# Per-group step order of the cross-attention phase: scores, maxima, side jobs and the value matmuls

A Trainium2 kernel in raw Bass, reviewed for correctness before it was run.

## The reference

~~~python
import numpy as np
import jax
import jax.numpy as jnp
def _softmax(x, axis=-1):
    return jax.nn.softmax(x, axis=axis)
def _gelu(x):
    return jax.nn.gelu(x, approximate=True)
def _silu(x):
    return jax.nn.silu(x)
def _sigmoid(x):
    return jax.nn.sigmoid(x)
def _layernorm(x, axis=-1, eps=1e-05):
    m = jnp.mean(x, axis=axis, keepdims=True)
    v = jnp.var(x, axis=axis, keepdims=True)
    return (x - m) / jnp.sqrt(v + eps)
def _scatter_add(tgt, idx, src, axis=0):
    return tgt.at[idx].add(src)
def _segment_sum(src, seg, n):
    return jax.ops.segment_sum(src, seg, n)
kernel_name = 'mk_xattn_ffn_d1_seqx_r4_f78b94'
def setup_inputs(seed: int=0):
    np.random.seed(seed)
    _w = jnp.asarray
    def _rec_inputs():
        import jax
        import jax.numpy as jnp
        _rk = jax.random.key(seed)
        x = 7.22e-05 + 1 * jax.random.normal(jax.random.fold_in(_rk, 1), (4, 512, 256), jnp.float32)
        _lenS = 512 - jax.random.randint(jax.random.fold_in(_rk, 7), (4,), 0, max(1, 512 // 4) + 1, jnp.int32)
        _lenS2 = 1024 - jax.random.randint(jax.random.fold_in(_rk, 8), (4,), 0, max(1, 1024 // 4) + 1, jnp.int32)
        _ctx_1024P = jax.random.normal(jax.random.fold_in(_rk, 11), (4, 16, 256), jnp.float32)
        _ctx_1024c = jax.random.dirichlet(jax.random.fold_in(_rk, 511), 0.3 * jnp.ones((16,), jnp.float32), (4, 1024))
        _ctx_1024t = jnp.einsum('bsk,bkd->bsd', _ctx_1024c, _ctx_1024P)
        _ctx_1024t = _ctx_1024t * jax.lax.rsqrt(jnp.mean(jnp.square(_ctx_1024t)) + 1e-12) * 0.953939
        ctx_1024 = 4.13588e-05 + 0.999923 * (_ctx_1024t + 0.3 * jax.random.normal(jax.random.fold_in(_rk, 611), (4, 1024, 256), jnp.float32))
        _validS = jnp.arange(512)[None, :] < _lenS[:, None]
        _validS2 = jnp.arange(1024)[None, :] < _lenS2[:, None]
        _causal = jnp.tril(jnp.ones((512, 512), dtype=bool))
        mask_BxS2_ik0 = jnp.where(jnp.broadcast_to(_validS2[:, :], (4, 1024)), 0, 1).astype(jnp.int32)
        return (x, ctx_1024, mask_BxS2_ik0)
    x, ctx_1024, mask_BxS2_ik0 = _rec_inputs()
    def _L0_xattn_setup():
        import jax, jax.numpy as jnp
        import numpy as np
        B, S, D, H = (4, 512, 256, 16)
        DK = D // H
        def _rope(x):
            s, d = (x.shape[-2], x.shape[-1])
            inv_freq = 1.0 / 10000.0 ** (jnp.arange(0, d, 2, dtype=jnp.float32) / d)
            angles = jnp.arange(s, dtype=jnp.float32)[:, None] * inv_freq[None, :]
            ang = jnp.repeat(angles, 2, axis=-1)
            cos, sin = (jnp.cos(ang), jnp.sin(ang))
            xp = x.reshape(*x.shape[:-1], d // 2, 2)
            rot = jnp.stack((-xp[..., 1], xp[..., 0]), axis=-1).reshape(x.shape)
            return x * cos + rot * sin
        key = jax.random.key(seed)
        ks = jax.random.split(key, 8)
        scale = 1.0 / np.sqrt(D)
        return {'q': jax.random.normal(ks[0], (B, S, D), dtype=jnp.float32), 'k': jax.random.normal(ks[1], (B, S, D), dtype=jnp.float32), 'v': jax.random.normal(ks[2], (B, S, D), dtype=jnp.float32), 'mask': jax.random.randint(ks[3], (B, S), 0, 2, dtype=jnp.int32), 'w_q': jax.random.normal(ks[4], (D, D), dtype=jnp.float32) * scale, 'w_k': jax.random.normal(ks[5], (D, D), dtype=jnp.float32) * scale, 'w_v': jax.random.normal(ks[6], (D, D), dtype=jnp.float32) * scale, 'w_o': jax.random.normal(ks[7], (D, D), dtype=jnp.float32) * scale}
    _L0_xattn_all = _L0_xattn_setup()
    _L0_xattn_in = {k: v for k, v in _L0_xattn_all.items() if k in ('w_q', 'w_k', 'w_v', 'w_o')}
    del _L0_xattn_all
    def _L0_ffn_setup():
        import jax, jax.numpy as jnp
        import numpy as np
        EPS = 1e-05
        NUM_HEADS = 16
        NUM_KV_HEADS = 4
        NUM_EXPERTS = 8
        TOP_K = 2
        def _layernorm(x, w, b):
            mu = jnp.mean(x, axis=-1, keepdims=True)
            var = jnp.mean((x - mu) ** 2, axis=-1, keepdims=True)
            return (x - mu) * jax.lax.rsqrt(var + EPS) * w + b
        key = jax.random.key(seed)
        ks = jax.random.split(key, 8)
        S, B, H = (256, 4, 256)
        F = 512
        hd = H // NUM_HEADS
        qkv_out = (NUM_HEADS + 2 * NUM_KV_HEADS) * hd
        w_scale = 0.02
        return {'hidden_states': jax.random.normal(ks[0], (S, B, H), jnp.float32), 'ln1_weight': jnp.ones((H,), jnp.float32), 'ln1_bias': jnp.zeros((H,), jnp.float32), 'ln2_weight': jnp.ones((H,), jnp.float32), 'ln2_bias': jnp.zeros((H,), jnp.float32), 'qkv_weight': jax.random.normal(ks[1], (qkv_out, H), jnp.float32) * w_scale, 'proj_weight': jax.random.normal(ks[2], (H, H), jnp.float32) * w_scale, 'router_weight': jax.random.normal(ks[3], (NUM_EXPERTS, H), jnp.float32) * w_scale, 'moe_w1': jax.random.normal(ks[4], (NUM_EXPERTS, H, F), jnp.float32) * w_scale, 'moe_w2': jax.random.normal(ks[5], (NUM_EXPERTS, F, H), jnp.float32) * w_scale}
    _L0_ffn_all = _L0_ffn_setup()
    _L0_ffn_in = {k: v for k, v in _L0_ffn_all.items() if k in ('ln1_weight', 'ln1_bias', 'ln2_weight', 'ln2_bias', 'qkv_weight', 'proj_weight', 'router_weight', 'moe_w1', 'moe_w2')}
    del _L0_ffn_all
    return {'x': x, 'ctx_1024': ctx_1024, 'mask_BxS2_ik0': mask_BxS2_ik0, 'L0_xattn_w_q': _L0_xattn_in['w_q'], 'L0_xattn_w_k': _L0_xattn_in['w_k'], 'L0_xattn_w_v': _L0_xattn_in['w_v'], 'L0_xattn_w_o': _L0_xattn_in['w_o'], 'L0_ffn_ln1_weight': _L0_ffn_in['ln1_weight'], 'L0_ffn_ln1_bias': _L0_ffn_in['ln1_bias'], 'L0_ffn_ln2_weight': _L0_ffn_in['ln2_weight'], 'L0_ffn_ln2_bias': _L0_ffn_in['ln2_bias'], 'L0_ffn_qkv_weight': _L0_ffn_in['qkv_weight'], 'L0_ffn_proj_weight': _L0_ffn_in['proj_weight'], 'L0_ffn_router_weight': _L0_ffn_in['router_weight'], 'L0_ffn_moe_w1': _L0_ffn_in['moe_w1'], 'L0_ffn_moe_w2': _L0_ffn_in['moe_w2']}
def reference(x, ctx_1024, mask_BxS2_ik0, L0_xattn_w_q, L0_xattn_w_k, L0_xattn_w_v, L0_xattn_w_o, L0_ffn_ln1_weight, L0_ffn_ln1_bias, L0_ffn_ln2_weight, L0_ffn_ln2_bias, L0_ffn_qkv_weight, L0_ffn_proj_weight, L0_ffn_router_weight, L0_ffn_moe_w1, L0_ffn_moe_w2):
    import jax
    import jax.numpy as jnp
    def _L0_xattn_ref(q, k, v, mask, w_q, w_k, w_v, w_o):
        import jax, jax.numpy as jnp
        import numpy as np
        B, S, D, H = (4, 512, 256, 16)
        DK = D // H
        def _rope(x):
            s, d = (x.shape[-2], x.shape[-1])
            inv_freq = 1.0 / 10000.0 ** (jnp.arange(0, d, 2, dtype=jnp.float32) / d)
            angles = jnp.arange(s, dtype=jnp.float32)[:, None] * inv_freq[None, :]
            ang = jnp.repeat(angles, 2, axis=-1)
            cos, sin = (jnp.cos(ang), jnp.sin(ang))
            xp = x.reshape(*x.shape[:-1], d // 2, 2)
            rot = jnp.stack((-xp[..., 1], xp[..., 0]), axis=-1).reshape(x.shape)
            return x * cos + rot * sin
        def split_heads(x):
            b, s, _ = x.shape
            return x.reshape(b, s, H, DK).transpose(0, 2, 1, 3)
        query = split_heads(q @ w_q.T)
        key_ = split_heads(k @ w_k.T)
        value = split_heads(v @ w_v.T)
        query = _rope(query)
        key_ = _rope(key_)
        scores = jnp.einsum('bhqd,bhkd->bhqk', query, key_) / np.sqrt(DK)
        scores = jnp.where(mask[:, None, None, :] == 0, -10000.0, scores)
        attn = jax.nn.softmax(scores, axis=-1)
        x = jnp.einsum('bhqk,bhkd->bhqd', attn, value)
        x = x.transpose(0, 2, 1, 3).reshape(q.shape[0], -1, H * DK)
        return x @ w_o.T
    def _L0_ffn_ref(hidden_states, ln1_weight, ln1_bias, ln2_weight, ln2_bias, qkv_weight, proj_weight, router_weight, moe_w1, moe_w2):
        import jax, jax.numpy as jnp
        import numpy as np
        EPS = 1e-05
        NUM_HEADS = 16
        NUM_KV_HEADS = 4
        NUM_EXPERTS = 8
        TOP_K = 2
        def _layernorm(x, w, b):
            mu = jnp.mean(x, axis=-1, keepdims=True)
            var = jnp.mean((x - mu) ** 2, axis=-1, keepdims=True)
            return (x - mu) * jax.lax.rsqrt(var + EPS) * w + b
        S, B, H = hidden_states.shape
        hd = H // NUM_HEADS
        rep = NUM_HEADS // NUM_KV_HEADS
        scale = 1.0 / hd ** 0.5
        ln1_out = _layernorm(hidden_states, ln1_weight, ln1_bias)
        qkv = jnp.einsum('sbh,oh->sbo', ln1_out, qkv_weight)
        q = qkv[..., :NUM_HEADS * hd].reshape(S, B, NUM_HEADS, hd)
        k = qkv[..., NUM_HEADS * hd:(NUM_HEADS + NUM_KV_HEADS) * hd].reshape(S, B, NUM_KV_HEADS, hd)
        v = qkv[..., (NUM_HEADS + NUM_KV_HEADS) * hd:].reshape(S, B, NUM_KV_HEADS, hd)
        k = jnp.repeat(k, rep, axis=2)
        v = jnp.repeat(v, rep, axis=2)
        scores = jnp.einsum('sbhd,tbhd->bhst', q, k) * scale
        causal = jnp.tril(jnp.ones((S, S), bool))
        scores = jnp.where(causal, scores, jnp.finfo(scores.dtype).min)
        probs = jax.nn.softmax(scores, axis=-1)
        attn = jnp.einsum('bhst,tbhd->sbhd', probs, v).reshape(S, B, H)
        proj_out = jnp.einsum('sbh,oh->sbo', attn, proj_weight)
        hidden_after_attn = hidden_states + proj_out
        ln2_out = _layernorm(hidden_after_attn, ln2_weight, ln2_bias)
        x = ln2_out.reshape(-1, H)
        logits = jnp.einsum('th,eh->te', x, router_weight)
        gate = jax.nn.softmax(logits, axis=-1)
        top_probs, top_idx = jax.lax.top_k(gate, TOP_K)
        h_mid = jax.nn.gelu(jnp.einsum('th,ehf->etf', x, moe_w1))
        expert_out = jnp.einsum('etf,efh->eth', h_mid, moe_w2)
        e_ids = jnp.arange(NUM_EXPERTS)[:, None, None]
        weights = jnp.sum(jnp.where(top_idx[None] == e_ids, top_probs[None], 0.0), axis=-1)
        moe_out = jnp.einsum('eth,et->th', expert_out, weights).reshape(S, B, H)
        return hidden_after_attn + moe_out
    x = x + _L0_xattn_ref(_layernorm(x, axis=-1), ctx_1024, ctx_1024, mask_BxS2_ik0, L0_xattn_w_q, L0_xattn_w_k, L0_xattn_w_v, L0_xattn_w_o)
    x = x + _L0_ffn_ref(_layernorm(x, axis=-1), L0_ffn_ln1_weight, L0_ffn_ln1_bias, L0_ffn_ln2_weight, L0_ffn_ln2_bias, L0_ffn_qkv_weight, L0_ffn_proj_weight, L0_ffn_router_weight, L0_ffn_moe_w1, L0_ffn_moe_w2)
    return x
_drawn_inputs = setup_inputs
def setup_inputs(seed=0):
    import zlib
    import numpy as np
    out = dict(_drawn_inputs(seed))
    spreads = {'L0_ffn_ln1_weight': (1.0, 0.6),
     'L0_ffn_ln1_bias': (0.0, 0.8),
     'L0_ffn_ln2_weight': (1.0, 0.6),
     'L0_ffn_ln2_bias': (0.0, 0.8)}
    factors = {'L0_ffn_router_weight': 6.762, 'L0_ffn_moe_w1': 6.035, 'L0_ffn_moe_w2': 5.846}
    for name, (base, spread) in spreads.items():
        noise = np.random.default_rng([zlib.crc32(name.encode()), seed]).standard_normal(out[name].shape)
        drawn = base * np.exp(spread * noise) if base else spread * noise
        out[name] = jnp.asarray(drawn.astype(out[name].dtype))
    for name, factor in factors.items():
        out[name] = (out[name] * factor).astype(out[name].dtype)
    return out
~~~

## The kernel before

This version passed the check below.

Parts that the change does not touch are left out, as marked.

~~~python
import numpy as np
import collections
import concourse.bass as bass
from concourse import mybir
from contextlib import ExitStack
F32 = mybir.dt.float32
F32R = mybir.dt.float32r
BF16 = mybir.dt.bfloat16
I32 = mybir.dt.int32
U32 = mybir.dt.uint32
ALU = mybir.AluOpType
ACT = mybir.ActivationFunctionType
AX = mybir.AxisListType
P = 128
B, SQ, SK, D = 4, 512, 1024, 256
H, DK = 16, 16
KC = D // P
QT, KT = SQ // P, SK // P
NT = B * QT
EPS = 1e-5
MASKED = -10000.0
PAIRS = 4
UNITS = 2 * B
QUADS = 2 * UNITS
GROUPS = QUADS * KT
R_MASK = 3 * DK
R_MAX = R_MASK + 1
R_ALL = R_MAX + 2
HALF = 64
def lead(quad):
    return 3 + 0.25 * max(quad - 5, 0)
GROUP_COST = 2.3
JOB_COST = {"q": 1.4, "k": 1.4, "v": 1.4, "oP": 1.4, "xT": 1.0, "oT": 1.0, "out": 0.5}
AHEAD = 4
def attention_order():
    def maxes(quad):
        return [("max", quad, hp, qt, kh) for hp in range(2) for qt in range(QT) for kh in range(2)] + [("nm", quad), ("mxt", quad)]
    before = [("rate", 0), ("xn", 0), ("w", "q"), ("c", 0, 1), ("w", "k"), ("mask", 0), ("xT", 0), ("k", 0, 1, 0), ("k", 0, 1, 1), ("rope", 0, 1), ("c", 0, 0),
              ("q", 0, 0), ("q", 0, 1), ("rope", 0, 2), ("k", 0, 0, 0), ("k", 0, 0, 1), ("rope", 0, 0), ("w", "v"), ("w", "o")]
    before += [("v", 0, g, n) for g in range(2) for n in range(2)]
    before += [("rate", 1), ("c", 1, 0), ("k", 1, 0, 0), ("k", 1, 0, 1), ("rope", 1, 0), ("c", 1, 1)] + maxes(0)
    before += [*maxes(1)[:2], ("k", 1, 1, 0), *maxes(1)[2:AHEAD], ("k", 1, 1, 1), ("rope", 1, 1)]
    timed = []
    for t in range(1, B):
        g = 32 * (t - 1)
        timed += [(g + 5.8, ("xn", t)), (g + 7, ("xT", t)), (g + 8.5, ("q", t, 0)), (g + 10, ("q", t, 1)), (g + 10, ("rope", t, 2))]
        timed += [(g + x, ("v", t, n // 2, n % 2)) for n, x in enumerate((11.5, 13.5, 15, 16.5))]
    for t in range(2, B):
        g = 32 * (t - 2)
        timed += [(g + 14.5, ("c", t, 0)), (g + 17.5, ("c", t, 1))]
        timed += [(g + x, ("k", t, n // 2, n % 2)) for n, x in enumerate((18.5, 21, 23.5, 26))] + [(g + 21, ("rope", t, 0)), (g + 26, ("rope", t, 1))]
    for quad in range(QUADS - 1):
        timed.append((8 * quad + 9.3, ("out", quad)))
    timed += [(GROUPS - 12.8, ("oT0", B - 1)), (GROUPS - 9.5, ("oP0", B - 1))]
    for b in range(B - 1):
        g = 32 * b + 32
        timed += [(g + 2.2, ("oT", b)), (g + 3.5, ("oP", b, 0)), (g + 5.5, ("oP", b, 1))]
    lengths = [GROUP_COST + sum(JOB_COST.get(j[0], 0) for t, j in timed if int(t) == g) for g in range(GROUPS)]
    begins = [sum(lengths[:g]) for g in range(GROUPS + 1)]
    def when(g):
        return begins[int(g)] + (g - int(g)) * lengths[int(g)]
    def place(time):
        g = next(g for g in range(GROUPS) if begins[g + 1] > time)
        return g + (time - begins[g]) / lengths[g]
    for quad in range(1, QUADS):
        first, last = when(max(8 * (quad - 1) - lead(quad - 1), 0)), when(8 * quad - lead(quad))
        todo = maxes(quad)[AHEAD if quad == 1 else 0:]
        timed += [(place(first + (last - first) * n / (len(todo) - 1)), j) for n, j in enumerate(todo[:-1])] + [(place(last) + 0.6, todo[-1])]
    timed.sort(key=lambda x: x[0])
    late = 1 + max(int(t) for t, j in timed if j[0] in ("max", "nm", "mxt"))
    def steps_of(g):
        here = [j for t, j in timed if int(t) == g]
        tops, rest = [[j for j in here if (j[0] == "max") == is_max] for is_max in (True, False)]
        if g >= late:
            return [("job", ("pair", g)), ("score", 4 * g + 2), ("score", 4 * g + 3), ("weigh", g - 1)] + [("job", j) for j in rest]
        steps = [("score", 4 * g)] + [("job", j) for j in tops[:1]] + [("score", 4 * g + 1)] + [("weigh", g - 1)] * (g > 0)
        steps += [("score", 4 * g + 2)] + [("job", j) for j in tops[1:2]] + [("score", 4 * g + 3)]
        return steps + [("job", j) for j in tops[2:] + rest]
    steps = [steps_of(g) for g in range(GROUPS)]
    after = [("moments", 0), ("warm", GROUPS), ("out", QUADS - 1), ("warm", GROUPS + 1), ("oT1", B - 1), ("warm", GROUPS + 2), ("oP1", B - 1, 0), ("tile0", 0), ("oP1", B - 1, 1), ("warm", GROUPS + 3)]
    after += [("root0", 0), ("again0", 0), ("root0", 1), ("rates0", 0)]
    order = before + [j for now in steps for what, j in now if what in ("job", "finish")] + after
    index = {j: n for n, j in enumerate(order)}
    assert len(index) == len(order)
    for b in range(1, B):
        assert index[("xT", b)] < index[("out", 4 * (b - 1))]
        assert b < 2 or index[("oT", b - 2)] < index[("xn", b)] and index[("oP", b - 2, 1)] < index[("xT", b)]
        assert index[("q", b, 1)] < index.get(("oT", b - 1), len(order))
        assert all(index[("v", b - 1, g, 1)] < index[("c", b, g)] for g in range(2))
    return order, index, before, steps, after
SEAM = {GROUPS: 4, GROUPS + 1: 7, GROUPS + 2: 4, GROUPS + 3: 8}
FILL = 684
FILL_AT = range(5, 62)
def cross_attention(nc, ctx, io, xt, wide, narrow, values, ident, mv1, rates, split_dram, list_dram):
    order, index, before, group_steps, after = attention_order()
    def sb(name, shape, dt=F32):
        return ctx.enter_context(nc.sbuf_tensor(name, shape, dt))
    def sem(name):
        return ctx.enter_context(nc.semaphore(name))
    rate1, rate2, shift1, shift2 = rates
    w_hi = {w: sb(f"w{w}_hi", [P, KC, D], F32R) for w in "qkvo"}
    w_lo = {w: sb(f"w{w}_lo", [P, KC, D], F32R) for w in "qkvo"}
    tab = sb("tab", [P, 2, 2, 512])
    mask_i = sb("mask_i", [B * KT, P], I32)
    mask_s = sb("mask_s", [B * KT, P])
    keep = [sb(f"keep{i}", [P, 512]) for i in range(2)]
    stats = sb("stats", [P, NT, 6])
    mv = sb("mv", [P, NT, 2])
    varc = sb("varc", [P, NT])
    std = sb("std", [P, NT])
    rstd = sb("rstd", [P, NT])
    xT_hi = sb("xT_hi", [P, KC, SQ], F32R)
    xT_lo = sb("xT_lo", [P, KC, SQ], F32R)
    craw = sb("craw", [P, KC, 512])
    c_hi = [sb(f"c_hi{i}", [P, KC, 512], F32R) for i in range(2)]
    c_lo = [sb(f"c_lo{i}", [P, KC, 512], F32R) for i in range(2)]
    turn_a = [sb(f"turn_a{i}", [P, 2, 512]) for i in range(2)]
    turn_b = [sb(f"turn_b{i}", [P, 2, 512]) for i in range(2)]
    qst = [sb(f"qst{i}", [P, PAIRS, SQ], F32R) for i in range(3)]
    kst = [sb(f"kst{i}", [P, PAIRS, SK], F32R) for i in range(3)]
    mx = [sb(f"mx{i}", [P, QT, 2, 2, 2]) for i in range(2)]
    nm = sb("nm", [P, QT, 2, 2])
    mh = [sb(f"mh{i}", [P, QT, 2, 2, 2], F32R) for i in range(2)]
    mxp, tiny = sb("mxp", [8, SQ]), sb("tiny", [P, 1])
    vaug = [sb(f"vaug{i}", [P, KT, H, DK + 1]) for i in range(2)]
    NP = 8
    probs = sb("probs", [P, NP, SQ])
    wraw = {w: probs[:, n, :].rearrange("p (k d) -> p k d", k=KC) for n, w in enumerate("qkvo")}
    turn_a.append(probs[:, 4:6, :])
    turn_b.append(probs[:, 6:8, :])
    outT = sb("outT", [P, SQ])
    ones = outT[0:2, :]
    rec = sb("rec", [P, 16])
    attn = sb("attn", [P, QT, D])
    xn = attn
    aT_hi, aT_lo = xT_hi, xT_lo
    q_dram = nc.dram_tensor("q_pieces", [B, 3, 2, P, SQ], F32, kind="Internal").ap()
    k_dram = nc.dram_tensor("k_pieces", [B, R_MAX, H, SK], F32, kind="Internal").ap()
    x_in = [sem(f"x_in{b}") for b in range(B)]
    w_in = {w: sem(f"w{w}_in") for w in "qkvo"}
    ident_in, mask_in = sem("ident_in"), sem("mask_in")
    tab_in = [sem(f"tab_in{i}") for i in range(2)]
    c_in, first_in, quad_in = sem("c_in"), sem("first_in"), sem("quad_in")
    ones_set, ones_in, mask_set = sem("ones_set"), sem("ones_in"), sem("mask_set")
    shut_out = [sem(f"shut_out{b}") for b in range(B)]
    keep_in = [sem(f"keep_in{i}") for i in range(2)]
    stack_in = [sem(f"stack_in{i}") for i in range(3)]
    split_in, split_out = [[sem(f"split_{n}{i}") for i in range(3)] for n in ("in", "out")]
    maxrow_in = [sem(f"maxrow_in{i}") for i in range(2)]
    turned_out = [sem(f"turned_out{i}") for i in range(3)]
    values_prepared, filled = sem("values_prepared"), sem("filled")
    var_set, std_set = sem("var_set"), sem("std_set")
    dve_step, pool_step = sem("dve_step"), sem("pool_step")
    pe_done, dve_done, act_done, pool_done = sem("pe_done"), sem("dve_done"), sem("act_done"), sem("pool_done")
    score_ready, exp_done, pv_done, outT_set = sem("score_ready"), sem("exp_done"), sem("pv_done"), sem("outT_set")
    BY_DVE = {("rope", 0, 2), ("rope", 0, 0)}
    def turned_by_dve(j):
        return ("rope", j[1], 2 if j[0] == "q" else j[2]) in BY_DVE
    def on_pe(j):
        return j[0] in ("xT", "q", "k", "v", "max", "mxt", "out", "oT", "oT0", "oT1", "oP", "oP0", "oP1", "warm")
    def on_act(j):
        return j[0] in ("w", "xT", "v", "mxt", "oT", "oT0", "oT1", "root0") or (j[0] in ("q", "k") and not turned_by_dve(j))
    def lo_by_pool(j):
        return j[0] == "c" and j[1] > 0 or j in (("w", "v"), ("w", "o"))
    def on_dve(j):
        return j[0] in ("xn", "xT", "max", "nm", "out", "oT", "oT0", "oT1", "oP", "oP1", "moments", "tile0", "again0", "rates0") or j in (("c", 0, 0), ("c", 0, 1)) or j in BY_DVE or (j[0] in ("q", "k") and turned_by_dve(j)) or (j[0] == "w" and not lo_by_pool(j))
    def on_pool(j):
        return lo_by_pool(j) or (j[0] == "rope" and j not in BY_DVE)
    def counted(mine):
        n, out = 0, {}
        for j in order:
            if mine(j):
                n += 1
                out[j] = n
        return out
    pe_no, act_no, dve_no, pool_no = counted(on_pe), counted(on_act), counted(on_dve), counted(on_pool)
    def in_ring(j):
        return j[0] in ("q", "k", "v", "mxt", "score")
    ring = [j for j in before if in_ring(j)]
    for now in group_steps:
        ring += [("score", j) if what == "score" else j for what, j in now if what == "score" or what in ("begin", "job") and in_ring(j)]
    ring_no = {j: n for n, j in enumerate(ring)}
    wide_slot, wide_before, held = {}, {}, None
    for j in order:
        if j[0] == "pair" or on_pe(j) and not in_ring(j) and j[0] != "warm":
            if j[0] == "oP1":
                wide_slot[j], wide_before[j] = held, None
                continue
            n = len(wide_slot) % 2 if held is None else 1 - held
            wide_slot[j] = n
            wide_before[j] = next((i for i in reversed(list(wide_slot)[:-1]) if wide_slot[i] == n), None)
            if j[0] == "oP0":
                held = n
    def by_pe(j):
        return pe_done, pe_no[j]
    def by_act(j):
        return act_done, act_no[j]
    def by_dve(j):
        return dve_done, dve_no[j]
    def by_pool(j):
        return pool_done, pool_no[j]
    def by_splitter(j):
        return by_pool(j) if lo_by_pool(j) else by_dve(j)
    def by_turner(j):
        return by_dve(j) if j in BY_DVE else by_pool(j)
    def turned(j):
        return {"oT0": slice(0, 1), "oT1": slice(1, KC)}.get(j[0], slice(0, KC))
    def slot_of(j):
        return narrow[ring_no[j] % 3][:, :] if in_ring(j) else wide[wide_slot[j]]
    def emptied(j):
        if j[0] == "score":
            return exp_done, j[1] + 1
        if j[0] == "pair":
            return exp_done, 4 * j[1] + 2
        return by_act(j) if in_ring(j) and not (j[0] in ("q", "k") and turned_by_dve(j)) else by_dve(j)
    def slot_emptied(j):
        if in_ring(j):
            return emptied(ring[ring_no[j] - 3]) if ring_no[j] >= 3 else None
        return emptied(wide_before[j]) if wide_before[j] else None
    def score_bank(n):
        return wide[wide_slot["pair", n // 4]][:, n % 4, :] if ("pair", n // 4) in wide_slot and n % 4 < 2 else narrow[ring_no["score", n] % 3][:, :]
    def last_before(j, kinds):
        return next((i for i in reversed(order[:index[j]]) if i[0] in kinds), None)
    blocks = [j for j in order if j[0] == "rope"]
    in_sets = [j for j in blocks if j != ("rope", 0, 2)]
    def set_of(b, part):
        return 2 if (b, part) == (0, 2) else in_sets.index(("rope", b, part)) % 2
    def sets_stored(j):
        i = set_of(*j[1:])
        return turned_out[i], 48 * (1 if i == 2 else in_sets.index(j) // 2 + 1)
    def set_before(j):
        return in_sets[in_sets.index(j) - 2] if j in in_sets[2:] else None
    c_blocks = [(j[1], j[2]) for j in order if j[0] == "c" and j[1:] != (0, 0)]
    k_blocks = [j for j in blocks if j[2] < 2]
    def kept(j):
        n = k_blocks.index(j)
        return keep_in[n % 2], 16 * (n // 2 + 1)
    block = ctx.enter_context(nc.Block())
    @block.sync
    def _(sp):
        def load_x(b):
            sp.dma_start(xt[:, QT * b:QT * b + QT, :],
                         io["x"][SQ * b:SQ * b + SQ, :].rearrange("(t p) d -> p t d", p=P)).then_inc(x_in[b], 16)
        def load_context(b, g):
            n = c_blocks.index((b, g))
            if n > 0:
                sp.wait_ge(*by_splitter(("c", *c_blocks[n - 1])))
            sp.dma_start(craw[:, :, :], io["ctxT"][:, SK * b + 512 * g:SK * b + 512 * g + 512].rearrange("(k p) t -> p k t", p=P)).then_inc(c_in, 16)
        def load_keep(b, g):
            n = k_blocks.index(("rope", b, g))
            if n >= 2:
                sp.wait_ge(*by_turner(k_blocks[n - 2]))
            sp.dma_start(keep[n % 2][:, :].bitcast(I32), io["mask"].rearrange("(b k) p -> b (k p)", b=B)[b:b + 1, 512 * g:512 * g + 512].to_broadcast([P, 512])).then_inc(keep_in[n % 2], 16)
        def store_turned(b, part):
            sp.wait_ge(*by_turner(("rope", b, part)))
            i = set_of(b, part)
            for n, src in enumerate((turn_a, turn_a, turn_b) if part == 2 else (turn_a, turn_b, turn_a)):
                if part == 2:
                    dst = q_dram[b, n].rearrange("e p t -> p e t")
                else:
                    dst = k_dram[b, DK * n:DK * n + DK, :, 512 * part:512 * part + 512].rearrange("(e d) h t -> (d h) e t", e=2)
                sp.dma_start(dst, src[i][:, :, :]).then_inc(turned_out[i], 16)
        def stored(b, part):
            sp.wait_ge(*sets_stored(("rope", b, part)))
        def landed(u, heads):
            return quad_in if u == 0 and heads.start == 0 else stack_in[u % 3]
        def freed(u):
            if u >= 3:
                sp.wait_ge(score_ready, 64 * (u - 2))
        def load_queries(u, heads=slice(0, PAIRS)):
            b, c = divmod(u, 2)
            freed(u)
            stored(b, 2)
            q = q_dram[b].rearrange("a e (d c i h) t -> c i (a e d) h t", c=2, i=2, h=PAIRS)[c]
            for i in range(2):
                sp.dma_start(qst[u % 3][HALF * i:HALF * i + R_MASK, heads, :].bitcast(F32), q[i][:, heads, :]).then_inc(landed(u, heads), 16)
        def load_keys(u, heads=slice(0, PAIRS), parts=(0, 1)):
            b, c = divmod(u, 2)
# ... lines 279 to 379 left out
    def _(pool):
        steps = [0]
        def step(ins):
            steps[0] += 1
            ins.then_inc(pool_step, 1)
        def settle():
            pool.wait_ge(pool_step, steps[0])
        nc.gpsimd.memset(ones, 1.0).then_inc(ones_set, 1)
        pool.wait_ge(ones_set, 1)
# ... lines 389 to 445 left out
    def _(act):
# ... lines 447 to 453 left out
        def fill(i):
            a, z = FILL * i, min(FILL * i + FILL, ROWS // P * WIDE)
            act.dma_start(list_dram.rearrange("(p a) c -> p (a c)", p=P)[:, a:z].bitcast(F32),
                          io["w1"].rearrange("e d f -> (e d f)").rearrange("(p n) -> p n", p=P)[:, 0:z - a]).then_inc(filled, 16)
        def job(j):
            kind = j[0]
            if kind == "rate":
# ... lines 461 to 515 left out
        for j in before:
            job(j)
        act.wait_ge(ident_in, 16)
        nc.scalar.activation(tiny[:, :], ident[:, 0:1], ACT.Exp)
# ... lines 520 to 523 left out
        for g, now in enumerate(group_steps):
            if g in FILL_AT:
                fill(FILL_AT.index(g))
            for what, j in now:
                if what == "score":
                    exponential(j)
                elif what == "weigh" and j % 8 == 7:
                    take_out(j // 8)
                elif what == "job" and j[0] == "pair":
                    exponential_of_pair(g)
                elif what in ("job", "finish"):
                    job(j)
        take_out(QUADS - 1)
        nc.scalar.activation(tiny[:, :], ident[:, 0:1], ACT.Sqrt)
        for j in after:
            job(j)
        act.wait_ge(filled, 16 * len(FILL_AT))
    @block.vector
    def _(dve):
        steps = [0]
        def step(ins):
            steps[0] += 1
            ins.then_inc(dve_step, 1)
        def settle():
            dve.wait_ge(dve_step, steps[0])
        def statistics(i, batches):
            for b in batches:
# ... lines 551 to 693 left out
    def _(pe):
# ... lines 695 to 751 left out
        def pair(g):
            if slot_emptied(("pair", g)):
                pe.wait_ge(*slot_emptied(("pair", g)))
            score(4 * g)
            score(4 * g + 1)
        def job(j):
            if j[0] == "pair":
                pair(j[1])
# ... lines 760 to 815 left out
            last.then_inc(pe_done, 1)
        def score(n):
            g, hq = divmod(n, 4)
            u, quad, kt = g // 16, g // 8, g % 8
            h, r = 2 * (quad % 2) + hq // 2, HALF * (hq % 2)
            if kt == 0 and hq == 0:
                pe.wait_ge(maxrow_in[quad % 2], 32 * (quad // 2 + 1))
            if ("score", n) in ring_no and slot_emptied(("score", n)):
                pe.wait_ge(*slot_emptied(("score", n)))
            nc.tensor.matmul(score_bank(n), kst[u % 3][r:r + R_ALL, h, P * kt:P * kt + P],
                             qst[u % 3][r:r + R_ALL, h, :], start=True, stop=True).then_inc(score_ready, 1)
        def weigh(g):
            b, kt = g // 32, g % 8
            pe.wait_ge(exp_done, 4 * g + 4)
# ... lines 830 to 840 left out
        for j in before:
            job(j)
        for now in group_steps:
            for what, j in now:
                if what == "score":
                    score(j)
                elif what == "weigh":
                    weigh(j)
                elif what == "begin":
                    begin(j)
                elif what == "finish":
                    finish(j)
                else:
                    job(j)
        weigh(GROUPS - 1)
        for j in after:
            job(j)
E_, F, EH = 8, 512, 4
FC = F // P
REP = H // EH
QKV = D + 2 * EH * DK
LEAST = -3.4028234663852886e38
TOKENS = B * SQ
TILES = 2 * TOKENS // P + E_ - 1
ROWS = (E_ - 1) * TOKENS + TILES * P
WIDE = D + 2
FAR = 1 << 24
def second_block_order():
    work = {"firstd": ("DVE", 0.75), "moments": ("DVE", 1.8), "root": ("ACT", 0.25), "again": ("DVE", 0.8), "rates": ("DVE", 0.8), "first": ("ACT", 2.1), "T": ("PE", 0.5), "yout": ("ACT", 0.75),
            "qkv": ("PE", 1.5), "qkvout": ("ACT", 0.5), "score": ("DVE", 0.0, 1.45, 2.0, 2.5), "top": ("DVE", 0.95), "exps": ("ACT", 0.4), "shares": ("DVE", 1.45), "v0": ("ACT", 0.45),
            "mix": ("DVE", 0.0, 0.75, 1.0, 1.25), "ao": ("PE", 0.5, 1.0, 1.5, 2.0), "aout": ("ACT", 0.6), "keep": ("ACT", 2.1), "proj": ("PE", 1.0), "hadd": ("DVE", 0.75), "res": ("POOL", 1.4),
            "stats": ("DVE", 1.2, 1.5), "rn": ("DVE", 0.45), "n2": ("ACT", 1.1), "n2d": ("DVE", 0.75), "twin": ("ACT", 1.05), "ids": ("DVE", 0.2), "T2": ("PE", 0.5), "full2": ("ACT", 0.8), "router": ("PE", 1.3),
            "gates": ("DVE", 2.75), "rexp": ("ACT", 0.25), "rank": ("PE", 0.8), "place": ("DVE", 1.8), "scatter": ("POOL", 10.3)}
    favour = {"ao": 3, "router": 3, "T2": -8, "T": 5, "moments": -8, "shares": 20, "gates": 5, "full2": 12, "twin": -8, "rexp": -12, "rn": -5, "n2d": 5, "stats": -8, "firstd": 3, "place": -8, "res": 8, "v0": 12, "score": -8, "keep": 20, "exps": -12, "rank": -5, "hadd": -5, "qkv": 3, "rates": 20, "first": 12, "qkvout": -8, "proj": 3, "root": -20, "n2": -8}
    tables = {"root": "root", "exps": "exp", "rexp": "exp"}
    needs = {("firstd", 0): [], ("moments", 0): [], ("root", 0, 0): [("moments", 0)], ("again", 0): [("root", 0, 0)], ("root", 0, 1): [("again", 0)], ("rates", 0): [("root", 0, 1)]}
    def add(item, *after):
        needs[item] = [i for i in after if i[1] >= 0]
    for j in range(QT):
# ... lines 880 to 887 left out
        for s in range(B):
            add(("qkv", j, s), ("yout", j, KC - 1), ("qkvout", j - (s < 2), (s + 2) % B))
            add(("qkvout", j, s), ("qkv", j, s), ("mix", j - 2, B - 1), ("v0", j - 2))
            if s > 0:
                add(("score", j, s), ("qkvout", j, s), ("qkvout", j, s - 1), ("ao", j - 1, s))
                add(("mix", j, s), ("shares", j))
            add(("ao", j, s), ("mix", j, s) if s > 0 else ("v0", j), ("aout", j - 1, KC - 1))
# ... lines 895 to 898 left out
        add(("v0", j), ("qkvout", j, 0), ("ao", j - 1, 0))
        add(("top", j), *(("score", j, s) for s in range(1, B)))
        add(("exps", j), ("top", j))
        add(("shares", j), ("exps", j))
# ... lines 903 to 946 left out
def second_block(nc, ctx, io, xt, wide, narrow, values, w1, w2, split_dram, ident, lncol, mv1, rates, list_dram, out, table, keep, far, y_first, y_in):
# ... lines 948 to 950 left out
    def sb(name, shape, dt=F32):
        return ctx.enter_context(nc.sbuf_tensor(name, shape, dt))
    def sem(name):
        return ctx.enter_context(nc.semaphore(name))
# ... lines 955 to 972 left out
    SLOT = (0, 1, 3, 6)
# ... lines 974 to 1005 left out
    LOAD_BEHIND = [("n2", j) for j in range(QT)] + [("twin", j) for j in range(QT)] + [("full2", j, 0) for j in range(QT)]
    ON_PE = ("T", "qkv", "ao", "proj", "T2", "router", "rank")
    ON_ACT = ("root", "first", "yout", "qkvout", "exps", "v0", "aout", "keep", "n2", "twin", "full2", "rexp")
    ON_DVE = ("moments", "again", "rates", "score", "top", "shares", "mix", "hadd", "stats", "rn", "gates", "place", "ids", "firstd", "n2d")
# ... lines 1010 to 1178 left out
    def _(dve):
        steps = [0]
        def step(ins):
            steps[0] += 1
            ins.then_inc(dve_step, 1)
        def settle():
            dve.wait_ge(dve_step, steps[0])
        def per_tile(a, n):
            return a.unsqueeze(2).to_broadcast([P, B, n])
# ... lines 1188 to 1194 left out
        for item in order:
# ... lines 1196 to 1221 left out
            elif kind == "rates":
# ... lines 1223 to 1228 left out
                last = nc.vector.scalar_tensor_tensor(out=shift2[:, 1:, :], in0=mv1[:, 1:, :, 0], scalar=-1.0, in1=rate2[:, 1:, :], op0=ALU.mult, op1=ALU.mult)
            elif kind == "score":
                j, s = item[1:]
                part = prod[:, SLOT[s]:SLOT[s] + s + 1, :]
# ... lines 1233 to 1457 left out
EARLY = 2
WARM_END, WARM_LANDED, WARM_FIRST = 45, 12, 8
WARM = {("T2", 3, 0): 22, ("router", 3): 3, ("T", 0, 0): 4, ("qkv", 0, 0): 6, ("qkv", 1, 0): 8}
SLOTS = 8
LANES = 4
PIECES = 6
def experts_block(nc, ctx, wide, narrow, values, w1, w2, ident, lncol, list_dram, out, table, keep, far, y_first, y_in):
    (w1_hi, w1_lo), (w2_hi, w2_lo) = w1, w2
    def sb(name, shape, dt=F32):
        return ctx.enter_context(nc.sbuf_tensor(name, shape, dt))
    def sem(name):
        return ctx.enter_context(nc.semaphore(name))
# ... lines 1470 to 1543 left out
    def _(dve):
# ... lines 1545 to 1552 left out
        def split_h(n):
            dve.wait_ge(h_hi_set, n + 1)
            nc.vector.tensor_tensor(hT_lo[n % 2][:, :, :], h_banks[n % 2], hT_hi[n % 2][:, :, :].bitcast(F32), ALU.subtract).then_inc(h_lo_set, 1)
        def weigh(n):
            dve.wait_ge(down_done, n + 1)
            dve.wait_ge(token_set, n + 1)
# ... lines 1559 to 1564 left out
        for n in range(TILES):
# ... lines 1566 to 1571 left out
            if n > 0:
                weigh(n - 1)
        split_h(TILES - 1)
        weigh(TILES - 1)
    @block.tensor
    def _(pe):
# ... lines 1578 to 1628 left out
def tables():
# ... lines 1630 to 1638 left out
    return {"tab": np.ascontiguousarray(turn), "ident": np.eye(P, dtype=np.float32), "iota": np.tile(experts, (P, 1)),
            "region": np.tile(TOKENS * experts, (P, 1)), "below": np.where(rows[:, None] < rows[None, :], one, np.uint16(0)),
            "every": np.full((P, P), one), "tokid": np.ascontiguousarray(tokid), "steps39": np.tile(np.arange(TILES, dtype=np.float32), (P, 1)), "lane": rows[:, None], "turns": np.tile(16.0 * ((np.arange(TILES, dtype=np.float32) - 1) // LANES), (P, 1)).astype(np.float32),
            "upto": np.tile((experts[None, :, None] >= experts[None, None, :]).astype(np.float32), (P, 1, 1))}
def program(nc, io, out):
    with ExitStack() as ctx:
        xt = ctx.enter_context(nc.sbuf_tensor("xt", [P, NT, D], F32))
        wide = [ctx.enter_context(nc.psum_tensor(f"wide{i}", [P, 2, 512], F32)) for i in range(2)]
        narrow = [ctx.enter_context(nc.psum_tensor(f"narrow{i}", [P, 512], F32)) for i in range(3)]
        values = ctx.enter_context(nc.psum_tensor("values", [P, 512], F32))
        ident = ctx.enter_context(nc.sbuf_tensor("ident", [P, P], F32))
        mv1 = ctx.enter_context(nc.sbuf_tensor("mv1", [P, QT, B, 2], F32))
        rates = [ctx.enter_context(nc.sbuf_tensor(n, [P, QT, B], F32)) for n in ("rate1", "rate2", "shift1", "shift2")]
        split_dram = {}
        for n in ("w1", "w2"):
            split_dram[n] = [[nc.dram_tensor(f"{n}_{half}{e}", [P, KC * F], F32, kind="Internal").ap() for half in ("hi", "lo")] for e in range(E_)]
        list_dram = nc.dram_tensor("list_rows", [ROWS, WIDE], U32, kind="Internal").ap()
        with ExitStack() as part:
            cross_attention(nc, part, io, xt, wide, narrow, values, ident, mv1, rates, split_dram, list_dram)
        w1 = [ctx.enter_context(nc.sbuf_tensor(f"w1_{n}", [P, E_, KC, F], F32R)) for n in ("hi", "lo")]
        w2 = [ctx.enter_context(nc.sbuf_tensor(f"w2_{n}", [P, E_, FC, D], F32R)) for n in ("hi", "lo")]
        table = ctx.enter_context(nc.sbuf_tensor("table", [1, 3, TILES], I32))
        keep = ctx.enter_context(nc.sbuf_tensor("keep", [P, TILES], I32))
        far = ctx.enter_context(nc.sbuf_tensor("far", [P, TILES], U32))
        y_first = ctx.enter_context(nc.sbuf_tensor("y_first", [P, EARLY, WIDE], F32))
        y_in = [ctx.enter_context(nc.semaphore(f"y_in{i}")) for i in range(SLOTS)]
        lncol = ctx.enter_context(nc.sbuf_tensor("lncol", [P, 4, KC], F32))
# ... lines 1666 to 1669 left out
def kernel(**inputs):
# ... lines 1671 to 1673 left out
    T = np.ascontiguousarray
# ... lines 1675 to 1690 left out
    io = {n: nc.dram_tensor("in_" + n, v.shape, mybir.dt.from_np(v.dtype), kind="ExternalInput").ap() for n, v in arrays.items()}
    out = nc.dram_tensor("out", (B * SQ, D), F32, kind="ExternalOutput").ap()
# ... lines 1693 to 1696 left out
~~~

## The change

Each attention group interleaves four score matmuls with the row-max jobs of a later quad, assorted side jobs (projections, transposes, output work) and the value matmuls of the previous group. The change runs the side jobs in the middle of the group, between the second and third score. It moves `("weigh", g - 1)` to the end of the group, so the tensor engine has other work while the previous group's exponentials finish. Ring slots, wide slots and completion counts are all derived from the resulting order, so they should follow the new schedule.

~~~diff
--- before.py
+++ after.py
@@ -72,11 +72,11 @@
         here = [j for t, j in timed if int(t) == g]
         tops, rest = [[j for j in here if (j[0] == "max") == is_max] for is_max in (True, False)]
         if g >= late:
             return [("job", ("pair", g)), ("score", 4 * g + 2), ("score", 4 * g + 3), ("weigh", g - 1)] + [("job", j) for j in rest]
-        steps = [("score", 4 * g)] + [("job", j) for j in tops[:1]] + [("score", 4 * g + 1)] + [("weigh", g - 1)] * (g > 0)
+        steps = [("score", 4 * g)] + [("job", j) for j in tops[:1]] + [("score", 4 * g + 1)] + [("job", j) for j in rest]
         steps += [("score", 4 * g + 2)] + [("job", j) for j in tops[1:2]] + [("score", 4 * g + 3)]
-        return steps + [("job", j) for j in tops[2:] + rest]
+        return steps + [("job", j) for j in tops[2:]] + [("weigh", g - 1)] * (g > 0)
     steps = [steps_of(g) for g in range(GROUPS)]
     after = [("moments", 0), ("warm", GROUPS), ("out", QUADS - 1), ("warm", GROUPS + 1), ("oT1", B - 1), ("warm", GROUPS + 2), ("oP1", B - 1, 0), ("tile0", 0), ("oP1", B - 1, 1), ("warm", GROUPS + 3)]
     after += [("root0", 0), ("again0", 0), ("root0", 1), ("rates0", 0)]
     order = before + [j for now in steps for what, j in now if what in ("job", "finish")] + after
~~~

## The check

The check is the build for the chip, then a run in the instruction-level simulator with its race detector on. The run must end, and the outputs must be finite and agree with the reference within bounds. The ways it can end:

A. it passes
B. a data race: two accesses to the same memory (SBUF, PSUM or DRAM) that nothing orders, a PSUM bank conflict among them
C. a semaphore race: a wait that different increments can meet, or an increment or clear that is not ordered with a wait and can change what the wait sees
D. deadlock or hang: instructions wait on each other for ever, whether the build finds the cycle, the simulator stops, or the run times out
E. NaN or inf turns up in an output or on the way
F. wrong values: finite, but they differ from the reference by more than the check allows
G. a read of memory that was never written or still holds another tile's data, or an access out of bounds
H. the build refuses the kernel: no space, an operand or instruction that the hardware rules do not allow, or a check of the builder such as low-precision accumulation
I. the chip stops the program with an error

## The review, before the run

**Probs ring.** `NP = 8` holds two groups. `weigh(g-1)` reads the four slots that group g does not write, and group g+1 reuses them. `weigh(g-1)` still precedes `score(4*g+4)` on PE, so the reuse wait can be met. `pe.wait_ge(exp_done, 4 * g + 4)` concerns exponentials issued earlier. Safe.

**values and outT.** `weigh(8q+7)` and `take_out(q)` now close group 8q+8 on PE and ACT. `("out", q)` sits at 8q+9.3, and below `late` the next quad's first weigh ends group 8q+9. Both still come after `take_out(q)`.

**PSUM slots.** `ring`, `wide_slot` and `wide_before` are rebuilt from the same step lists that PE and ACT walk, so each slot still waits on its true previous user. A `q`, `k` or `v` projection between scores 4g+1 and 4g+2 waits for its slot only on an earlier ring entry. Groups from `late` = 116 keep their old form, with `mxt` of quad 15 in group 115.

**Asserts and buffer reuse.** The `index` assertions compare jobs in different groups, or jobs in `before`, which is unchanged. Safe.

**Max against nm: least trusted.** `rest` holds every job that is not "max", so it includes `("nm", quad)` and `("mxt", quad)`. The old order was all tops, then rest. The new order is tops[0], rest, tops[1], tops[2:]. If one group holds two maxima of a quad together with that quad's nm, nm now runs before the last maximum.

Jobs are spaced d = (last − first)/17, or (last − first)/13 for quad 1. The last two maxima sit at last−3d and last−2d, and nm at last−d.

- Quads 2–5 end on a 2.3-long group (12, 20, 28, 36). Since 3d exceeds 3.2, both maxima cannot fit. Quad 1 has one maximum in group 4.
- Quads 7, 8, 11, 12 and 13 have exactly one own maximum beside nm. It is tops[0], so it stays first. In quad 13, 3d = 3.41 against length 3.3.
- Quads 6, 10, 14 and 15 have no own maximum in nm's group.
- Quad 9: first = when(60.25), last = when(68). The lengths are 1.725 + 4·2.3 + 2.8 + 3.3 (oT) + 3.7 (oP) = 20.725, so d = 1.219 and 3d = 3.657 < 3.7. Group 67 therefore holds `("max",9,1,3,0)`, `("max",9,1,3,1)`, `("oP",1,0)` and `("nm",9)`.

The new sequence in group 67 is score 268, max(…,0), score 269, oP, nm(9), score 270, max(…,1), score 271. `nm` is ordered ahead of an input it needs. No assertion covers this pair.

The effect depends on the DVE wait in nm, which is not shown. The Trainium skill's page "VectorE: DVE Perf Modes" says same-engine order does not make a read-after-write safe, so nm must wait on a semaphore for the maxima.

- If the wait names the last maximum, in the style of `by_dve(("max", quad, 1, QT - 1, 1))`, DVE waits on an increment from its own later job and hangs. PE, ACT and SP then stop behind it.
- If it waits on the preceding count or on `last_before`, nm reads the value that quad 7 left in `mx[1]`. That value is written, finite and from an unmasked key half, because kept keys all lie at index 768 or above. The softmax shift cancels, scores are of order one, and the result would stay within bounds. Only a batch with no kept keys (about 1 in 257) would give inf or NaN.

**Races.** In the second case the late maximum writes `mx[1]` after nm's read on the same engine. nm's own dependent steps probably force a wait in between. Named job counts otherwise stay consistent.

The inversion is certain. Whether it hangs or is hidden by shift invariance is the open point, and no visible line closes it. The helpers `by_dve(j)` and `by_pe(j)` make a wait on a named job the file's usual form.

A 0.42, B 0.04, C 0.01, D 0.45, E 0.02, F 0.04, G 0.01, H 0.01, I 0.00

Forecast: D

## The result

The version deadlocked.

~~~text
DeadlockException: Deadlock detected!
simulate(): machine quiescent with 41 timeline(s) still parked — deadlock:
  core 0 I-1671: parked on SemWait { wait: SyncWait { sync_type: semaphore, id: 144, ant_name: Some("pe_done"), wait_mode: sem_ge_imm, wait_value: Some(221), wait_reg: None }, receive_overhead_ns: 4 }
  core 0 I-227: parked on SemWait { wait: SyncWait { sync_type: semaphore, id: 146, ant_name: Some("act_done"), wait_mode: sem_ge_imm, wait_value: Some(49), wait_reg: None }, receive_overhead_ns: 0 }
  core 0 I-2988: parked on SemWait { wait: SyncWait { sync_type: semaphore, id: 145, ant_name: Some("dve_done"), wait_mode: sem_ge_imm, wait_value: Some(199), wait_reg: None }, receive_overhead_ns: 7 }
  core 0 I-2990: parked on DeviceAcquire { device: Engine { engine: DVE, component: WAIT_STAGE }, role: OTHER, parts: DeviceParts { mask: 65535, mode: 0 } }
  core 0 I-466: parked on SemWait { wait: SyncWait { sync_type: semaphore, id: 146, ant_name: Some("act_done"), wait_mode: sem_ge_imm, wait_value: Some(52), wait_reg: None }, receive_overhead_ns: 8 }
  core 0 I-5272: parked on DeviceAcquire { device: Engine { engine: PE, component: WAIT_STAGE }, role: OTHER, parts: DeviceParts { mask: 65535, mode: 0 } }
  core 0 I-5272: parked on SemWait { wait: SyncWait { sync_type: semaphore, id: 145, ant_name: Some("dve_done"), wait_mode: sem_ge_imm, wait_value: Some(198), wait_reg: None }, receive_overhead_ns: 29 }
  core 0 I-5273: parked on DeviceAcquire { device: Engine { engine: PE, component: WAIT_STAGE }, role: OTHER, parts: DeviceParts { mask: 65535, mode: 0 } }
  core 0 I-5274: parked on DeviceAcquire { device: Engine { engine: PE, component: WAIT_STAGE }, role: OTHER, parts: DeviceParts { mask: 65535, mode: 0 } }
  core 0 I-5275: parked on DeviceAcquire { device: Engine { engine: PE, component: WAIT_STAGE }, role: OTHER, parts: DeviceParts { mask: 65535, mode: 0 } }
  core 0 I-5277: parked on DeviceAcquire { device: Engine { engine: PE, component: WAIT_STAGE }, role: OTHER, parts: DeviceParts { mask: 65535, mode: 0 } }
  core 0 I-5279: parked on DeviceAcquire { device: Engine { engine: PE, component: WAIT_STAGE }, role: OTHER, parts: DeviceParts { mask: 65535, mode: 0 } }
  core 0 I-5280: parked on DeviceAcquire { device: Engine { engine: PE, component: WAIT_STAGE }, role: OTHER, parts: DeviceParts { mask: 65535, mode: 0 } }
  core 0 I-5282: parked on DeviceAcquire { device: Engine { engine: PE, component: WAIT_STAGE }, role: OTHER, parts: DeviceParts { mask: 65535, mode: 0 } }
  core 0
~~~

## The repair

A later version passed the same check. Against the failing version:

~~~diff
--- before.py
+++ after.py
@@ -67,21 +67,21 @@
         todo = maxes(quad)[AHEAD if quad == 1 else 0:]
         timed += [(place(first + (last - first) * n / (len(todo) - 1)), j) for n, j in enumerate(todo[:-1])] + [(place(last) + 0.6, todo[-1])]
     timed.sort(key=lambda x: x[0])
     late = 1 + max(int(t) for t, j in timed if j[0] in ("max", "nm", "mxt"))
     def steps_of(g):
         here = [j for t, j in timed if int(t) == g]
         tops, rest = [[j for j in here if (j[0] == "max") == is_max] for is_max in (True, False)]
         if g >= late:
             return [("job", ("pair", g)), ("score", 4 * g + 2), ("score", 4 * g + 3), ("weigh", g - 1)] + [("job", j) for j in rest]
-        steps = [("score", 4 * g)] + [("job", j) for j in tops[:1]] + [("score", 4 * g + 1)] + [("job", j) for j in rest]
+        steps = [("score", 4 * g)] + [("job", j) for j in tops[:1]] + [("score", 4 * g + 1)] + [("job", j) for j in rest if j[0] != "nm"]
         steps += [("score", 4 * g + 2)] + [("job", j) for j in tops[1:2]] + [("score", 4 * g + 3)]
-        return steps + [("job", j) for j in tops[2:]] + [("weigh", g - 1)] * (g > 0)
+        return steps + [("job", j) for j in tops[2:] + [j for j in rest if j[0] == "nm"]] + [("weigh", g - 1)] * (g > 0)
     steps = [steps_of(g) for g in range(GROUPS)]
     after = [("moments", 0), ("warm", GROUPS), ("out", QUADS - 1), ("warm", GROUPS + 1), ("oT1", B - 1), ("warm", GROUPS + 2), ("oP1", B - 1, 0), ("tile0", 0), ("oP1", B - 1, 1), ("warm", GROUPS + 3)]
     after += [("root0", 0), ("again0", 0), ("root0", 1), ("rates0", 0)]
     order = before + [j for now in steps for what, j in now if what in ("job", "finish")] + after
     index = {j: n for n, j in enumerate(order)}
     assert len(index) == len(order)
     for b in range(1, B):
         assert index[("xT", b)] < index[("out", 4 * (b - 1))]
         assert b < 2 or index[("oT", b - 2)] < index[("xn", b)] and index[("oP", b - 2, 1)] < index[("xT", b)]
~~~

## Why

**The lines.** The changed `steps_of` emits `tops[:1]`, then all of `rest`, then `tops[1:2]` and `tops[2:]`. `rest` holds every job that is not `"max"`, so `("nm", quad)` is in it. A group holding two maxima of a quad together with its nm therefore runs nm before the second maximum.

**Where it happens.** Quad 9 spreads 17 jobs from `when(60.25)` to `when(68)`. That span is 1.725 + 4·2.3 + 2.8 + 3.3 + 3.7 = 20.725, so the spacing is 1.219. The last two maxima and nm lie 3.657, 2.438 and 1.219 before the end of group 67, which is 3.7 long. All three fall in group 67, with `("oP", 1, 0)` at 67.5.

**DVE numbers.** `counted(on_dve)` numbers jobs by their place in `order`.
- `before` holds 33 DVE jobs.
- Quad 1 adds 13 and quads 2–8 add 119, giving 165.
- xn and xT for batches 1 and 2 add 4, out 0–7 add 8, giving 177.
- `("oT", 0)`, its two oP jobs and `("oT", 1)` add 4, giving 181.
- Quad 9's first 14 maxima make 195.

Group 67 before the change numbered max(9,1,3,0) 196, max(9,1,3,1) 197, oP 198 and nm 199. After it: max(9,1,3,0) 196, oP 197, nm 198, max(9,1,3,1) 199.

**The cycle.** In DVE code order nm (198) stands before the last maximum (199). The tool shows I-2988 parked on `dve_done` at 199, and the neighbouring I-2990 queued for DVE's wait stage. nm thus waits for an increment that only a later job in its own queue can make.

The other waits follow from the same counts.
- PE's I-5272 waits for `dve_done` 198, which is nm(9). The PE job that needs it is `("mxt", 9)`, in group 68 (68.6). Counted the same way, after max(10,0,0,0) at 220, it is PE job 221.
- I-1671 waits for `pe_done` 221, the job mxt(9). On ACT, mxt(9) is job 49.
- I-227 waits for `act_done` 49. I-466 waits for 52, which by count is `("q", 3, 1)`, further down ACT's order.

Everything printed waits behind nm, directly or through these.

**The repair.** `if j[0] != "nm"` takes nm out of the middle. `tops[2:] + [j for j in rest if j[0] == "nm"]` puts it behind every maximum of its group. Group 67 becomes 196, oP 197, max(9,1,3,1) 198, nm 199, so the wait names an earlier job.

This cures the order rather than silencing the check. mxt stays in the middle, which is safe. It sits at `place(last) + 0.6`, and by the spacing nm always falls in an earlier group.

The move of `("weigh", g - 1)` to the group's end is kept unchanged in the passing version, so it does not cause the deadlock by itself, and the cycle counted above does not pass through it. The `late` branch is also untouched.

**Not settled.** nm's body, the DVE loop over the jobs and the PE body of mxt are among the lines left out. That nm's wait names the quad's last maximum is inferred from 198 and 199. The message does not name the engine of I-2988, I-1671, I-227 or I-466, and the list is cut short.

## On a chip

It would very likely hang on a chip too. The Trainium skill's PSUM page describes the VectorE queue as strict FIFO, so a wait placed ahead of the only instruction that can satisfy it never ends, and the page on debugging hangs lists unsatisfiable semaphore waits as a kernel-level cause. Not run on a chip.

## The review in hindsight

The review was right, and one step decided it. It noticed that `rest` also holds nm, and it then worked out group lengths quad by quad instead of trusting that nm comes last. That singled out quad 9 and group 67 (3.657 < 3.7), and the tool's numbers match that place exactly.

Its doubt between D and A turned on nm's wait, which is among the lines left out. Its first branch, a wait naming the last maximum, is what the run bears out. Its second branch, a stale but harmless maximum, did not occur.

It could have gone one step further and numbered the jobs with `counted(on_dve)`. That gives nm 198 and the last maximum 199, and shows the exact wait value to expect under the first branch. It would not have settled what nm waits on.

## What to carry to other kernels

When a static schedule derives its semaphore counts from the emitted order, the counts follow any reordering, but the dependencies do not. A consumer whose wait names its producer, moved ahead of that producer on the same in-order engine, becomes a wait on that engine's own later increment. When a change moves a catch-all list such as "everything that is not max", list the kinds it holds and check each against the jobs it now overtakes. Do this in every group where they can meet: here the visible arithmetic put nm beside two of its own maxima in group 67, and an assertion such as `index[last max] < index[nm]` would have refused the order at build time (not run).
